# A change to a kernel

A Trainium2 kernel in raw Bass. Each change is traced through the code before it is run; then its result is given, and at the end why.

## The inputs

From the reference program:

~~~python
kernel_name = 'mk_adj_preln_d2_adj_512_ff51d0'
_drawn_inputs = setup_inputs
def setup_inputs(seed: int = 0):
    np.random.seed(seed)
    _w = jnp.asarray
    def _rec_inputs():
        import jax
        import jax.numpy as jnp
        _gk = jax.random.key(seed)
        x = -0.000125 + 0.9999 * jax.random.normal(jax.random.fold_in(_gk, 1), (16, 1024, 512), jnp.float32)
        _a = jax.random.bernoulli(jax.random.fold_in(_gk, 2), 0.03125, (1024, 1024))
        _af = _a.astype(jnp.float32)
        adj = _af
        return x, adj
    x, adj = _rec_inputs()
    def _L0_gnn_setup():
        import jax, jax.numpy as jnp
        import numpy as np
        ALPHA = 0.2
        key = jax.random.key(seed)
        k0, k1, k2, k3 = jax.random.split(key, 4)
        B, N, C, F = (64, 1024, 512, 512)
        x = jax.random.normal(k0, (B, N, C), dtype=jnp.float32)
        W = jax.random.normal(k1, (C, F), dtype=jnp.float32) * (1.414 / np.sqrt(C + F))
        a = jax.random.normal(k2, (2 * F, 1), dtype=jnp.float32) * (1.414 / np.sqrt(2 * F + 1))
        beta = jnp.ones((1,), dtype=jnp.float32)
        mask = (jax.random.uniform(k3, (N, N)) < 0.3).astype(jnp.float32)
        return {'x': x, 'W': W, 'a': a, 'beta': beta, 'mask': mask}
    _L0_gnn_all = _L0_gnn_setup()
    _L0_gnn_in = {k: v for k, v in _L0_gnn_all.items() if k in ('W', 'a', 'beta', )}
    del _L0_gnn_all
    def _L1_gnn_setup():
        import jax, jax.numpy as jnp
        import numpy as np
        B, N, D, O = (8, 4096, 512, 512)
        key = jax.random.key(seed)
        k1, k2, k3, k4 = jax.random.split(key, 4)
        x = jax.random.normal(k1, (B, N, D), dtype=jnp.float32)
        adj = jax.random.uniform(k2, (N, N), dtype=jnp.float32)
        weight = jax.random.normal(k3, (D, O), dtype=jnp.float32) * 0.02
        bias = jax.random.normal(k4, (O,), dtype=jnp.float32) * 0.02
        return {'x': x, 'adj': adj, 'weight': weight, 'bias': bias}
    _L1_gnn_all = _L1_gnn_setup()
    _L1_gnn_in = {k: v for k, v in _L1_gnn_all.items() if k in ('weight', 'bias', )}
    del _L1_gnn_all
    return {
        "x": x,
        "adj": adj,
        "L0_gnn_W": _L0_gnn_in["W"],
        "L0_gnn_a": _L0_gnn_in["a"],
        "L0_gnn_beta": _L0_gnn_in["beta"],
        "L1_gnn_weight": _L1_gnn_in["weight"],
        "L1_gnn_bias": _L1_gnn_in["bias"],
    }
def setup_inputs(seed=0):
    import zlib
    import numpy as np
    out = dict(_drawn_inputs(seed))
    spreads = {}
    factors = {'L0_gnn_a': 8.0, 'L1_gnn_bias': 8.0}
    for name, (base, spread) in spreads.items():
        noise = np.random.default_rng([zlib.crc32(name.encode()), seed]).standard_normal(out[name].shape)
        drawn = base * np.exp(spread * noise) if base else spread * noise
        out[name] = jnp.asarray(drawn.astype(out[name].dtype))
    for name, factor in factors.items():
        out[name] = (out[name] * factor).astype(out[name].dtype)
    return out
~~~

## The kernel

This version passes the check below. Parts that the changes do not touch are left out, as marked.

~~~python
from contextlib import ExitStack
import concourse.bass as bass
from concourse import mybir
F32 = mybir.dt.float32
F16 = mybir.dt.float16
I32 = mybir.dt.int32
ALU = mybir.AluOpType
ACT = mybir.ActivationFunctionType
AX = mybir.AxisListType
ABSMAX = bass.bass_isa.ReduceOp.absmax
P = 128
SLOTS = 32
STAGES = 3
EPS = 1e-5
SLOPE = 0.2
HUGE = 3.0e38
TINY = 1.0e-30
# ... lines 18 to 30 stand in the diff
BLOCKS = [("att", 0, 1), ("y", 0, 2), ("y", 1, 2), ("out", 0, 2), ("gw", 0, 1), ("att", 1, 1), ("out", 1, 2), ("gw", 1, 1)]
def tile_at(times, time):
    return times.index(time) if time in times else None
def tiles_at(times, time):
    return [n for n, t in enumerate(times) if t == time]
class Batch:
    def __init__(self, pair, offset):
        self.pair, self.offset = pair, offset
        self.number = 2 * pair + offset
        self.parity = offset % 2
    def count(self, per_batch, done):
# ... lines 42 to 47 stand in the diff
def two_layers(nc, x, adj, W, a, beta, weight, bias, out):
    B, N, C = x.shape
    T = N // P
    K = C // P
    HALF = N // 2
    TH = T // 2
# ... lines 54 to 64 stand in the diff
        for r in (B, B + 1):
            iteration(edge(r), edge(r - 1))
    with ExitStack() as ctx:
        def sb(name, shape, dt):
            return ctx.enter_context(nc.sbuf_tensor(name, shape, dt))
        def sem(name):
            return ctx.enter_context(nc.semaphore(name))
        ident = sb("ident", [P, P], F32)
# ... lines 73 to 78 stand in the diff
        pow2 = sb("pow2", [P, 5], F32)
        inv2 = sb("inv2", [P, 5], F32)
        scale = sb("scale", [P, 7], F32)
        w_scale, w2_scale, adj_scale, p_scale, g_scale, z_scale, o_scale = (scale[:, k:k + 1] for k in range(7))
        inexact = sb("inexact", [P, 1], I32)
        v_cols = sb("v_cols", [P, 2 * K], F32)
        v_rows = sb("v_rows", [P, 2, C], F32)
        bias_rows = sb("bias_rows", [P, C], F32)
        w_hi = sb("w_hi", [P, K, C], F16)
        w_lo = sb("w_lo", [P, K, C], F16)
        w2_hi = sb("w2_hi", [P, K, C], F16)
        w2_lo = sb("w2_lo", [P, K, C], F16)
        adjT_hi = sb("adjT_hi", [P, T, N], F16)
        adjT_lo = sb("adjT_lo", [P, T, N], F16)
# ... lines 93 to 105 left out
        adj_in = sb("adj_in", [P, 2, N], F32)
        probs = sb("probs", [P, 2, N], F32)
# ... lines 108 to 113 left out
        rows_hi = sb("rows_hi", [P, 2, N], F16)
        rows_lo = sb("rows_lo", [P, 2, N], F16)
        PT = sb("PT", [P, 2, T, N], F16)
        PT_hi, PT_lo = PT[:, 0], PT[:, 1]
        gT_hi = sb("gT_hi", [P, K, HALF], F16)
        gT_lo = sb("gT_lo", [P, K, HALF], F16)
        elu = sb("elu", [P, 2, C], F32)
        x1 = sb("x1", [P, T, C], F32)
        stats1 = sb("stats1", [P, T, 6], F32)
        mean1 = sb("mean1", [P, T, 2], F32)
        var1 = sb("var1", [P, T], F32)
        rstd1 = sb("rstd1", [P, T], F32)
        shift1 = sb("shift1", [P, T], F32)
        h1 = sb("h1", [P, 2, C], F32)
        h1_hi = sb("h1_hi", [P, T, C], F16)
# ... lines 129 to 139 stand in the diff
        w2_loaded = sem("w2_loaded")
# ... lines 141 to 159 stand in the diff
        x_reloaded = [sem(f"x_reloaded{k}") for k in range(T)]
        stored = [sem(f"stored{k}") for k in range(T)]
        stats0_taken = sem("stats0_taken")
        mean0_ready = sem("mean0_ready")
        var0_ready = sem("var0_ready")
        rstd0_ready = sem("rstd0_ready")
        shift0_ready = sem("shift0_ready")
        h0_ready = sem("h0_ready")
# ... lines 168 to 175 left out
        masked_ready = sem("masked_ready")
# ... lines 177 to 203 left out
        yT_hi_ready = sem("yT_hi_ready")
# ... lines 205 to 208 left out
        def wait_apart(eng, *waits):
            waits = [(sem, value if isinstance(value, int) else eng.to_reg(value)) for sem, value in waits]
            eng.wait_ge(consts_ready, 4)
            for sem, value in waits:
                at_least(eng, sem, value)
        block = ctx.enter_context(nc.Block())
        @block.sync
        def _(sp):
            sp.dma_start(W_in.rearrange("p (k c) -> p k c", k=K), W.rearrange("(k p) c -> p k c", p=P)).then_inc(w_loaded, 16)
# ... lines 218 to 227 stand in the diff
                for n in tiles_at(OUT, time):
                    sp.wait_ge(result_ready, b.count(T, n + 1))
# ... lines 230 to 237 stand in the diff
                                   (att_done, b.count(T, TH * (n // TH + 1) - T)))
                    for rows, turned in ((rows_hi, PT_hi), (rows_lo, PT_lo)):
                        sp.dma_start_transpose(turned[:, :, n * P:(n + 1) * P], rows[:, n % 2, :])\
                            .then_inc(rows_turned[n % 2], 16)
                for n in tiles_at(LOAD_X, time):
                    at_least(sp, h0_ready, b.count(T, n + 1 - 4))
# ... lines 244 to 256 stand in the diff
        @block.gpsimd
        def _(pool):
            pool.memset(ident[:, :], 0.0).then_inc(consts_ready, 1)
            pool.memset(ones[:, :], 1.0).then_inc(consts_ready, 1)
            pool.memset(minus_half[:, :], -0.5).then_inc(consts_ready, 1)
            pool.wait_ge(consts_ready, 1)
            pool.affine_select(out=ident[:, :], in_=ident[:, :], compare_op=ALU.not_equal, fill=1.0, base=0,
                               pattern=[[-1, P]], channel_multiplier=1).then_inc(consts_ready, 1)
            pool.wait_ge(consts_ready, 4)
            pool.wait_ge(v_cols_ready, 2 * K)
# ... lines 267 to 278 stand in the diff
                                   ALU.mult, ALU.add).then_inc(var_sem, 1)
                pool.wait_ge(var_sem, b.count(T, n + 1))
                pool.tensor_tensor(rstd[:, n:n + 1], var[:, n:n + 1], minus_half[:, :], ALU.pow).then_inc(rstd_sem, 1)
                wait_apart(pool, (rstd_sem, b.count(T, n + 1)))
                pool.tensor_scalar(shift[:, n:n + 1], mean[:, n, 0:1], rstd[:, n:n + 1], -1.0,
                                   ALU.mult, ALU.mult).then_inc(shift_sem, 1)
            def step(b, time):
                for n in tiles_at([t + 1 for t in GW], time):
                    norm_scale(b, n, mean1_ready, mean1, var1_ready, var1, rstd1_ready, rstd1, shift1_ready, shift1)
                for n in tiles_at([t + 1 for t in PRE], time):
                    wait_apart(pool, (masked_ready, b.count(T, n + 1)))
                    pool.tensor_scalar(minus_top[:, n:n + 1], top[:, n:n + 1], -1.0, None, ALU.mult)\
                        .then_inc(minus_top_ready, 1)
                for n in tiles_at([t + 2 for t in PRE], time):
                    wait_apart(pool, (exp_ready, b.count(T, n + 1)),
                                     (diag_added, b.count(T, n + 1 - T)))
                    pool.tensor_scalar(beta_denom[:, n:n + 1], denom[:, b.parity, n:n + 1], betas[:, 0:1], None, ALU.mult)\
# ... lines 296 to 302 stand in the diff
                        .then_inc(s2_diag_ready, 1)
                for n in tiles_at([t + 3 for t in GW], time):
                    pool.wait_ge(h1_hi_ready, b.count(T, n + 1))
                    pool.tensor_tensor(h1_lo[:, n, :], h1[:, n % 2, :], h1_hi[:, n, :], ALU.subtract)\
                        .then_inc(h1_lo_ready, 1)
                for n in tiles_at([t + 5 for t in GW], time):
                    pool.tensor_tensor(x1[:, n, :], x1[:, n, :], bias_rows[:, :], ALU.add).then_inc(x1_bias_ready, 1)
                for n in tiles_at([t + 2 for t in LN0], time):
                    pool.wait_ge(h0_hi_ready, b.count(T, n + 1))
                    at_least(pool, att_done, b.count(T, -T))
                    pool.tensor_tensor(h0_lo[:, b.parity, n, :], h0[:, n % 2, :], h0_hi[:, b.parity, n, :], ALU.subtract)\
                        .then_inc(h0_lo_ready, 1)
            def group(b, time):
                for n in tiles_at(GW, time):
# ... lines 317 to 326 stand in the diff
        @block.scalar
# ... lines 328 to 338 stand in the diff
                    at_least(act, rows_turned[n % 2], b.count(128, 32 * (n // 2)))
                    act.activation(rows_hi[:, n % 2, :], probs[:, n % 2, :], ACT.Copy, scale=p_scale)\
                        .then_inc(rows_hi_ready, 1)
                for n in tiles_at([t + 2 for t in PRE], time):
                    act.wait_ge(minus_top_ready, b.count(T, n + 1))
                    act.activation(probs[:, n % 2, :], probs[:, n % 2, :], ACT.Exp, bias=minus_top[:, n:n + 1],
                                   accum_out=denom[:, b.parity, n:n + 1]).then_inc(exp_ready, 1)
                for n in tiles_at([t + 3 for t in GW], time):
                    act.wait_ge(h1_ready, b.count(T, n + 1))
                    act.activation(h1_hi[:, n, :], h1[:, n % 2, :], ACT.Copy).then_inc(h1_hi_ready, 1)
                for n in tiles_at([t + 2 for t in GW], time):
                    act.wait_ge(shift1_ready, b.count(T, n + 1))
                    at_least(act, h1_lo_ready, b.count(T, n + 1 - 2))
                    act.activation(h1[:, n % 2, :], x1[:, n, :], ACT.Relu, bias=shift1[:, n:n + 1],
                                   scale=rstd1[:, n:n + 1]).then_inc(h1_ready, 1)
                for n in tiles_at([t + 2 for t in LN0], time):
                    act.wait_ge(h0_ready, b.count(T, n + 1))
                    at_least(act, att_done, b.count(T, -T))
                    act.activation(h0_hi[:, b.parity, n, :], h0[:, n % 2, :], ACT.Copy).then_inc(h0_hi_ready, 1)
                for n in tiles_at([t + 1 for t in LN0], time):
                    act.wait_ge(shift0_ready, b.count(T, n + 1))
                    at_least(act, h0_lo_ready, b.count(T, n + 1 - 2))
                    at_least(act, s2_ready, b.count(T, n + 1 - 2))
                    act.activation(h0[:, n % 2, :], x_in[:, n % 4, :], ACT.Relu, bias=shift0[:, n:n + 1],
                                   scale=rstd0[:, n:n + 1]).then_inc(h0_ready, 1)
# ... lines 364 to 371 stand in the diff
                for n in tiles_at(ATT, time):
                    half, c = divmod(n, K)
                    act.wait_ge(att_done, b.count(T, n + 1))
                    act.activation(gT_hi[:, c, :], sums[c][:, :], ACT.Copy, scale=g_scale).then_inc(gT_hi_ready, 1)
                for n in tiles_at(GW, time):
                    act.wait_ge(gw_done, b.count(T, n + 1))
                    act.wait_ge(z_rows_ready, b.count(1, 1))
                    at_least(act, x1_ready, b.count(T, n + 1 - 2))
                    act.activation(elu[:, n % 2, :], sums[n % 4][:, :], ACT.Exp, scale=z_rows[:, b.parity, n:n + 1])\
                        .then_inc(elu_exp_ready, 1)
                for n in tiles_at(Y, time):
# ... lines 383 to 393 stand in the diff
        @block.vector
        def _(dve):
            dve.wait_ge(w_loaded, 16)
            dve.wait_ge(a_loaded, 32)
            for k in range(2 * K):
                if k >= 1:
# ... lines 400 to 452 stand in the diff
                    dve.scalar_tensor_tensor(rows_lo[:, n % 2, :], probs[:, n % 2, :], p_scale, rows_hi[:, n % 2, :],
                                             ALU.mult, ALU.subtract).then_inc(rows_lo_ready, 1)
                for n in tiles_at([t + 3 for t in PRE], time):
                    own = probs[:, n % 2, n * P:(n + 1) * P]
                    dve.wait_ge(beta_denom_ready, b.count(T, n + 1))
                    dve.scalar_tensor_tensor(own, ident[:, :], beta_denom[:, n:n + 1], own, ALU.mult, ALU.add)\
                        .then_inc(diag_added, 1)
                if time == RECIP:
                    dve.wait_ge(exp_ready, b.count(T, T))
                    at_least(dve, z_rows_ready, b.count(1, 0))
                    dve.reciprocal(inv_denom[:, :], denom[:, b.parity, :]).then_inc(inv_denom_ready, 1)
                    dve.wait_ge(inv_denom_ready, b.count(1, 1))
                    dve.tensor_scalar(z_rows[:, b.parity, :], inv_denom[:, :], z_scale, None, ALU.mult).then_inc(z_rows_ready, 1)
                for n in tiles_at([t + 1 for t in GW], time):
                    dve.wait_ge(x1_ready, b.count(T, n + 1))
                    dve.bn_stats(stats1[:, n, :], x1[:, n, :]).then_inc(stats1_taken, 1)
                    wait_apart(dve, (stats1_taken, b.count(T, n + 1)))
                    dve.bn_aggr(mean1[:, n, :], stats1[:, n, :]).then_inc(mean1_ready, 1)
                for n in tiles_at([t + 1 for t in PRE], time):
                    own = probs[:, n % 2, :]
                    dve.wait_ge(scores_ready, b.count(T, n + 1))
                    dve.scalar_tensor_tensor(own, own, SLOPE, own, ALU.mult, ALU.max).then_inc(leaky_ready, 1)
                    wait_apart(dve, (leaky_ready, b.count(T, n + 1)),
                                    (adj_loaded[n % 2], b.count(64, 16 * (n // 2 + 1))))
                    dve.tensor_tensor_reduce(own, own, adj_in[:, n % 2, :], 1.0, -HUGE, ALU.mult, ALU.max, top[:, n:n + 1])\
                        .then_inc(masked_ready, 1)
                for n in tiles_at([t + 2 for t in LN0], time):
                    dve.wait_ge(h0_ready, b.count(T, n + 1))
                    at_least(dve, s2_ready, b.count(T, n))
                    dve.tensor_tensor_reduce(junk[:, :], h0[:, n % 2, :], v_rows[:, 0, :], 1.0, 0.0, ALU.mult, ALU.add,
                                             s1[:, b.parity, n:n + 1]).then_inc(s1_ready, 1)
                    dve.wait_ge(s1_ready, b.count(T, n + 1))
                    dve.tensor_tensor_reduce(junk[:, :], h0[:, n % 2, :], v_rows[:, 1, :], 1.0, 0.0, ALU.mult, ALU.add,
                                             s2[:, n:n + 1]).then_inc(s2_ready, 1)
                for n in tiles_at(LN0, time):
# ... lines 488 to 491 left out
            def group(b, time):
                for n in tiles_at(ATT, time):
                    c = n % K
                    dve.wait_ge(gT_hi_ready, b.count(T, n + 1))
                    dve.scalar_tensor_tensor(gT_lo[:, c, :], sums[c][:, :], g_scale, gT_hi[:, c, :], ALU.mult, ALU.subtract)\
                        .then_inc(gT_lo_ready, 1)
                for n in tiles_at(GW, time):
                    own = elu[:, n % 2, :]
                    dve.wait_ge(elu_exp_ready, b.count(T, n + 1))
                    dve.tensor_scalar(own, own, 1.0, -1.0, ALU.min, ALU.add).then_inc(elu_low_ready, 1)
                    dve.wait_ge(elu_low_ready, b.count(T, n + 1))
                    dve.scalar_tensor_tensor(own, sums[n % 4][:, :], z_rows[:, b.parity, n:n + 1], own, ALU.mult, ALU.max)\
                        .then_inc(elu_ready, 1)
# ... lines 505 to 511 stand in the diff
                    dve.wait_ge(out_done, b.count(T, n + 1))
                    dve.wait_ge(x1_bias_ready, b.count(T, n + 1))
                    dve.scalar_tensor_tensor(x1[:, n, :], sums[n % 4][:, :], o_scale, x1[:, n, :], ALU.mult, ALU.add)\
                        .then_inc(result_ready, 1)
            def iteration(batches, _):
# ... lines 517 to 522 stand in the diff
        @block.tensor
# ... lines 524 to 549 stand in the diff
                    present = batches if back <= k else last_batches
                    if stage in present:
                        at_least(pe, emptied[kind], present[stage].count(T, TH * half + i + 1))
                        return
            def products(bank, pairs):
                for j, (stationary, moving) in enumerate(pairs):
                    last = pe.matmul(bank, stationary, moving, start=(j == 0), stop=(j == len(pairs) - 1))
                return last
            def group(b, time, batches, last_batches):
                bank_free((time % SLOTS) // TH, time % TH, batches, last_batches)
                for n in tiles_at(ATT, time):
                    half, c = divmod(n, K)
                    cols, rows = slice(c * P, (c + 1) * P), slice(half * HALF, (half + 1) * HALF)
                    if c == 0:
                        for turned in rows_turned:
                            pe.wait_ge(turned, b.count(128, 64 * (half + 1)))
                        pe.wait_ge(h0_lo_ready, b.count(T, T))
                    products(sums[c][:, :], [
                        pair for j in range(T) for pair in (
                            (h0_hi[:, b.parity, j, cols], PT_hi[:, j, rows]),
                            (h0_hi[:, b.parity, j, cols], PT_lo[:, j, rows]),
                            (h0_lo[:, b.parity, j, cols], PT_hi[:, j, rows]))
# ... lines 572 to 577 stand in the diff
                            (gT_hi[:, c, rows], w_hi[:, c, :]),
                            (gT_hi[:, c, rows], w_lo[:, c, :]),
                            (gT_lo[:, c, rows], w_hi[:, c, :]))
                    ]).then_inc(gw_done, 1)
                for n in tiles_at(Y, time):
                    half, d = divmod(n, K)
                    cols, rows = slice(d * P, (d + 1) * P), slice(half * HALF, (half + 1) * HALF)
                    if n == 0:
# ... lines 586 to 592 stand in the diff
                        pe.matmul(bank, h1_hi[:, j, cols], adjT_hi[:, j, rows], start=False, stop=False)
                    for j in range(T):
                        last = pe.matmul(bank, h1_lo[:, j, cols], adjT_hi[:, j, rows], start=False, stop=(j == T - 1))
                    last.then_inc(y_done, 1)
                for n in tiles_at(OUT, time):
                    rows = slice(n * P, (n + 1) * P)
                    pe.wait_ge(yT_lo_ready, b.count(T, TH * (n // TH + 1)))
                    products(sums[n % 4][:, :], [
                        pair for d in range(K) for pair in (
                            (yT_hi[:, d, rows], w2_hi[:, d, :]),
                            (yT_hi[:, d, rows], w2_lo[:, d, :]),
# ... lines 604 to 613 stand in the diff
                    for stage in batches:
                        time = SLOTS * stage + slot
                        if time in ATT + GW + Y + OUT:
# ... lines 617 to 623 stand in the diff
    import numpy as _np
    import concourse.bacc as _bacc
    from concourse import mybir as _mybir
    from concourse.bass_utils import run_bass_kernel_spmd as _run
    nc = _bacc.Bacc("TRN2", target_bir_lowering=False, num_devices=1, dynamic_dma_scratch_size=1024)
    arrays, args = {}, []
    for name in _INS:
        a = _np.ascontiguousarray(inputs[name])
        arrays[f"in_{name}_dram"] = a
        args.append(nc.dram_tensor(f"in_{name}_dram", a.shape, _mybir.dt.from_np(a.dtype), kind="ExternalInput").ap())
    for i, (shape, dtype) in enumerate(_OUTS):
        dt = _mybir.dt.from_np(_np.dtype(dtype))
        args.append(nc.dram_tensor(f"out_{i}_dram", shape, dt, kind="ExternalOutput").ap())
# ... lines 637 to 639 left out
~~~

## The check

Each version is built for the chip and then run in the instruction-level simulator with its race detector on. The run must end, and the outputs must be finite and agree with the reference within bounds. A version can fail by a data race, a semaphore race, a deadlock, NaN or inf, wrong values, a read of memory that it has not written, or a refusal by the build. The simulator fills memory that was never written with NaN and refuses most reads of bytes that still belong to an earlier tile.

## Change 1, to the kernel above

~~~diff
--- before.py
+++ after.py
@@ -18,13 +18,21 @@
 EXPONENT = 0x7F800000
 H_SCALE = 2.0 ** 11
 TOP = 2.0 ** 14
+Y_SCALE = 2.0 ** 10
 LN0 = [0, 1, 2, 4, 6, 8, 10, 11]
+SPREAD = [6, 7, 8, 10, 12, 14, 16, 17]
 PRE = [17, 19, 22, 25, 32, 35, 38, 41]
 RECIP = PRE[7] + 4
 ATT = [32, 33, 34, 35, 52, 53, 54, 55]
 GW = [48, 49, 50, 51, 60, 61, 62, 63]
 Y = [68, 69, 70, 71, 72, 73, 74, 75]
 OUT = [76, 77, 78, 79, 88, 89, 90, 91]
+SUM_ADJ = [0, 1, 2, 3, 4, 5, 6, 7]
+SUM_W = [1, 5]
+SCALES = 13
+SPLIT = [29, 37]
+PARTS = [t + 2 for t in PRE]
+INEXACT = PARTS[7] + 3
 LOAD_X = [0, 0, 0, 0] + [t + 2 for t in LN0[:4]]
 LOAD_ADJ = [8, 11] + [t + 2 for t in PRE[:6]]
 RELOAD_X = [t - SLOTS + 1 for t in OUT]
@@ -42,6 +50,9 @@
         return (2 * per_batch) * self.pair + (per_batch * self.offset + done)
     def before(self):
         return Batch(self.pair, self.offset - 1)
+    @property
+    def first(self):
+        return isinstance(self.number, int) and self.number == 0
 def at_least(eng, sem, value):
     if not isinstance(value, int) or value > 0:
         eng.wait_ge(sem, value)
@@ -54,11 +65,13 @@
     assert (T, K, W.shape[1], weight.shape[1]) == (8, 4, C, C)
     def live(pair, r):
         return {s: Batch(pair, r - s) for s in range(STAGES)}
-    def run(eng, iteration):
+    def run(eng, iteration, before_loop=None):
         def edge(r):
             return {s: b for s, b in live(0, r).items() if 0 <= b.offset < B}
         for r in range(2):
             iteration(edge(r), edge(r - 1))
+        if before_loop:
+            before_loop()
         with eng.Fori(0, (B - 2) // 2) as pair:
             for r in (2, 3):
                 iteration(live(pair, r), live(pair, r - 1))
@@ -73,6 +86,8 @@
         ones = sb("ones", [P, P], F32)
         minus_half = sb("minus_half", [P, 1], F32)
         betas = sb("betas", [P, 1], F32)
+        adj_sums = sb("adj_sums", [P, T], F32)
+        low_sums = sb("low_sums", [P, T], F32)
         peak = sb("peak", [P, 4], F32)
         peaks = sb("peaks", [P, 4], F32)
         bound = sb("bound", [P, 5], F32)
@@ -129,11 +144,13 @@
         h1_lo = sb("h1_lo", [P, T, C], F16)
         yT_hi = sb("yT_hi", [P, K, N], F16)
         yT_lo = sb("yT_lo", [P, K, N], F16)
-        W_in = probs[:, :, :].rearrange("p u n -> p (u n)")
-        w2_in = x1[:, 0:K, :].rearrange("p k c -> p (k c)")
+        W_in = x1[:, 0:K, :].rearrange("p k c -> p (k c)")
+        w2_in = x1[:, K:2 * K, :].rearrange("p k c -> p (k c)")
         a_rows = h1
-        v_diag = adj_in[:, 0, :].rearrange("p (k i) -> p k i", k=2 * K)
-        adj_all = PT[:, :, :, :].rearrange("p l t n -> p (l t n)").bitcast(F32).rearrange("p (t n) -> p t n", t=T)
+        v_diag = rows_hi[:, :, :].rearrange("p u n -> p (u n)").bitcast(F32).rearrange("p (k i) -> p k i", k=2 * K)
+        abs_w = probs[:, :, :].rearrange("p u n -> p (u n)")
+        adj_rows_hi, adj_rows_lo = (yT[:, :, :] for yT in (yT_hi, yT_lo))
+        abs_low = h1_lo[:, :, :].rearrange("p (k u) c -> p k (u c)", k=4)
         s2_rows = [ctx.enter_context(nc.psum_tensor(f"s2_rows{k}", [P, N], F32)) for k in range(2)]
         sums = [ctx.enter_context(nc.psum_tensor(f"sums{k}", [P, C], F32)) for k in range(4)]
         w_loaded = sem("w_loaded")
@@ -141,19 +158,23 @@
         a_loaded = sem("a_loaded")
         bias_loaded = sem("bias_loaded")
         beta_loaded = sem("beta_loaded")
-        adj_all_loaded = sem("adj_all_loaded")
         consts_ready = sem("consts_ready")
         v_cols_ready = sem("v_cols_ready")
         v_diag_ready = sem("v_diag_ready")
         v_spread = sem("v_spread")
         v_rows_ready = sem("v_rows_ready")
+        w_summed = sem("w_summed")
+        sum_loaded = [sem(f"sum_loaded{k}") for k in range(2)]
+        adj_summed = sem("adj_summed")
         peak_ready = sem("peak_ready")
         peaks_ready = sem("peaks_ready")
         scale_step = sem("scale_step")
+        w_hi_ready = sem("w_hi_ready")
         w_split = sem("w_split")
-        adj_turned = sem("adj_turned")
-        adjT_hi_ready = sem("adjT_hi_ready")
-        adjT_lo_ready = sem("adjT_lo_ready")
+        adj_hi_ready = sem("adj_hi_ready")
+        adj_lo_ready = sem("adj_lo_ready")
+        low_summed = sem("low_summed")
+        adj_turned = [sem(f"adj_turned{k}") for k in range(4)]
         inexact_ready = sem("inexact_ready")
         x_loaded = [sem(f"x_loaded{k}") for k in range(4)]
         adj_loaded = [sem(f"adj_loaded{k}") for k in range(2)]
@@ -218,10 +239,6 @@
             for k in range(2):
                 sp.dma_start(a_rows[:, k, :], a[k * C:(k + 1) * C, 0].partition_broadcast(P)).then_inc(a_loaded, 16)
             sp.dma_start(betas[:, :], beta.partition_broadcast(P)).then_inc(beta_loaded, 16)
-            for t in range(T):
-                sp.dma_start(adj_all[:, t, :], adj[t * P:(t + 1) * P, :]).then_inc(adj_all_loaded, 16)
-            sp.dma_start(w2_in.rearrange("p (k c) -> p k c", k=K), weight.rearrange("(k p) c -> p k c", p=P)).then_inc(w2_loaded, 16)
-            sp.dma_start(bias_rows[:, :], bias.partition_broadcast(P)).then_inc(bias_loaded, 16)
             def tile_of(tensor, b, n):
                 return tensor[bass.ds(b.number, 1), n * P:(n + 1) * P, :].rearrange("o p c -> (o p) c")
             def step(b, time):
@@ -230,8 +247,8 @@
                     sp.dma_start(tile_of(out, b, n), x1[:, n, :]).then_inc(stored[n], 16)
                 for n in tiles_at(RELOAD_X, time):
                     at_least(sp, stored[n], b.count(16, 0))
-                    if b.offset == 0:
-                        sp.wait_ge(w_split, 4)
+                    if b.first:
+                        sp.wait_ge(w_split, 1 + n // K)
                     sp.dma_start(x1[:, n, :], tile_of(x, b, n)).then_inc(x_reloaded[n], 16)
                 for n in tiles_at([t + 5 for t in PRE], time):
                     wait_apart(sp, (rows_lo_ready, b.count(T, n + 1)),
@@ -244,13 +261,32 @@
                     sp.dma_start(x_in[:, n % 4, :], tile_of(x, b, n)).then_inc(x_loaded[n % 4], 16)
                 for n in tiles_at(LOAD_ADJ, time):
                     at_least(sp, masked_ready, b.count(T, n + 1 - 2))
-                    if b.offset == 0 and n == 0:
-                        sp.wait_ge(v_spread, 1)
+                    if b.first and n == 0:
+                        sp.wait_ge(adj_summed, T)
+                    elif b.first and n >= 2:
+                        sp.wait_ge(adj_lo_ready, n + 1 - 2)
                     sp.dma_start(adj_in[:, n % 2, :], adj[n * P:(n + 1) * P, :]).then_inc(adj_loaded[n % 2], 16)
+            def setup(time):
+                for n in tiles_at(SUM_ADJ, time):
+                    if n >= 2:
+                        sp.wait_ge(adj_summed, n + 1 - 2)
+                    sp.dma_start(adj_in[:, n % 2, :], adj[n * P:(n + 1) * P, :]).then_inc(sum_loaded[n % 2], 16)
+                if time == SUM_W[1] - 3:
+                    sp.dma_start(w2_in.rearrange("p (k c) -> p k c", k=K), weight.rearrange("(k p) c -> p k c", p=P))\
+                        .then_inc(w2_loaded, 16)
+                if time == SUM_W[1]:
+                    sp.dma_start(bias_rows[:, :], bias.partition_broadcast(P)).then_inc(bias_loaded, 16)
+                for n in tiles_at([t + 1 for t in PARTS], time):
+                    sp.wait_ge(adj_lo_ready, n + 1)
+                    for rows, turned in ((adj_rows_hi, adjT_hi), (adj_rows_lo, adjT_lo)):
+                        sp.dma_start_transpose(turned[:, :, n * P:(n + 1) * P], rows[:, n % 4, :])\
+                            .then_inc(adj_turned[n % 4], 16)
             def iteration(batches, _):
                 for slot in range(SLOTS):
                     for stage in sorted(batches, reverse=True):
                         step(batches[stage], SLOTS * stage + slot)
+                        if batches[stage].first:
+                            setup(SLOTS * stage + slot)
             run(sp, iteration)
             for n in range(T):
                 sp.wait_ge(stored[n], 16 * B)
@@ -267,12 +303,7 @@
             for k in range(2 * K):
                 pool.tensor_scalar(v_diag[:, k, :], ident[:, :], v_cols[:, k:k + 1], None, ALU.mult)\
                     .then_inc(v_diag_ready, 1)
-            pool.wait_ge(peak_ready, 3)
-            pool.partition_all_reduce(peaks[:, 0:3], peak[:, 0:3], P, ABSMAX).then_inc(peaks_ready, 1)
-            pool.wait_ge(peak_ready, 4)
-            pool.partition_all_reduce(peaks[:, 3:4], peak[:, 3:4], P, ABSMAX).then_inc(peaks_ready, 1)
             pool.wait_ge(beta_loaded, 16)
-            pool.wait_ge(bias_loaded, 16)
             def norm_scale(b, n, mean_sem, mean, var_sem, var, rstd_sem, rstd, shift_sem, shift):
                 wait_apart(pool, (mean_sem, b.count(T, n + 1)))
                 pool.tensor_scalar(var[:, n:n + 1], mean[:, n, 1:2], H_SCALE ** -2, EPS * H_SCALE ** -2,
@@ -296,7 +327,7 @@
                         .then_inc(beta_denom_ready, 1)
                 for n in tiles_at(LN0, time):
                     norm_scale(b, n, mean0_ready, mean0, var0_ready, var0, rstd0_ready, rstd0, shift0_ready, shift0)
-                for n in tiles_at([t + 3 for t in LN0], time):
+                for n in tiles_at([t - 1 for t in SPREAD], time):
                     wait_apart(pool, (s2_ready, b.count(T, n + 1)),
                                      (s2_spread, b.count(T, n + 1 - 2)))
                     pool.tensor_scalar(s2_diag[:, n % 2, :], ident[:, :], s2[:, n:n + 1], None, ALU.mult)\
@@ -317,10 +348,21 @@
                     pool.wait_ge(elu_ready, b.count(T, n + 1))
                     pool.wait_ge(x_reloaded[n], b.count(16, 16))
                     pool.tensor_tensor(x1[:, n, :], x1[:, n, :], elu[:, n % 2, :], ALU.add).then_inc(x1_ready, 1)
+            def setup(time):
+                if time == SCALES - 1:
+                    pool.wait_ge(w_summed, 2)
+                    pool.wait_ge(peak_ready, 1)
+                    pool.partition_all_reduce(peaks[:, 0:3], peak[:, 0:3], P, ABSMAX).then_inc(peaks_ready, 1)
+                    pool.wait_ge(bias_loaded, 16)
+                if time == INEXACT:
+                    pool.wait_ge(peak_ready, 2)
+                    pool.partition_all_reduce(peaks[:, 3:4], peak[:, 3:4], P, ABSMAX).then_inc(peaks_ready, 1)
             def iteration(batches, _):
                 for slot in range(SLOTS):
                     for stage in sorted(batches, reverse=True):
                         step(batches[stage], SLOTS * stage + slot)
+                        if batches[stage].first:
+                            setup(SLOTS * stage + slot)
                     for stage in batches:
                         group(batches[stage], SLOTS * stage + slot)
             run(pool, iteration)
@@ -328,11 +370,33 @@
         def _(act):
             act.wait_ge(v_spread, 1)
             act.activation(v_rows[:, :, :].rearrange("p k c -> p (k c)"), s2_rows[0][:, :], ACT.Copy).then_inc(v_rows_ready, 1)
-            act.wait_ge(scale_step, 13)
-            for t in range(T):
-                act.wait_ge(adj_turned, t + 1)
-                act.activation(adjT_hi[:, :, t * P:(t + 1) * P], s2_rows[(t + 1) % 2][:, :].rearrange("p (t i) -> p t i", t=T),
-                               ACT.Copy, scale=adj_scale).then_inc(adjT_hi_ready, 1)
+            def setup(time):
+                for n in tiles_at(SUM_ADJ, time):
+                    act.wait_ge(sum_loaded[n % 2], 16 * (n // 2 + 1))
+                    act.activation(adj_in[:, n % 2, :], adj_in[:, n % 2, :], ACT.Abs, accum_out=adj_sums[:, n:n + 1])\
+                        .then_inc(adj_summed, 1)
+                for k in tiles_at(SUM_W, time):
+                    act.wait_ge((w_loaded, w2_loaded)[k], 16)
+                    if k == 1:
+                        act.wait_ge(w_summed, 1)
+                    act.activation(abs_w, (W_in, w2_in)[k], ACT.Abs, accum_out=peak[:, k:k + 1]).then_inc(w_summed, 1)
+                if time == SCALES:
+                    act.wait_ge(scale_step, 13)
+                for k in tiles_at(SPLIT, time):
+                    act.activation((w_hi, w2_hi)[k][:, :, :].rearrange("p k c -> p (k c)"), (W_in, w2_in)[k], ACT.Copy,
+                                   scale=(w_scale, w2_scale)[k]).then_inc(w_hi_ready, 1)
+                for n in tiles_at(PARTS, time):
+                    act.wait_ge(adj_loaded[n % 2], 16 * (n // 2 + 1))
+                    if n >= 4:
+                        act.wait_ge(adj_turned[n % 4], 32)
+                    act.activation(adj_rows_hi[:, n % 4, :], adj_in[:, n % 2, :], ACT.Copy, scale=adj_scale)\
+                        .then_inc(adj_hi_ready, 1)
+                for n in tiles_at([t + 1 for t in PARTS], time):
+                    act.wait_ge(adj_lo_ready, n + 1)
+                    if n >= 4:
+                        act.wait_ge(low_summed, n + 1 - 4)
+                    act.activation(abs_low[:, n % 4, :], adj_rows_lo[:, n % 4, :], ACT.Abs, accum_out=low_sums[:, n:n + 1])\
+                        .then_inc(low_summed, 1)
             def step(b, time):
                 for n in tiles_at([t + 4 for t in PRE], time):
                     act.wait_ge(diag_added, b.count(T, n + 1))
@@ -364,8 +428,8 @@
                 for n in tiles_at(PRE, time):
                     act.wait_ge(s2_spread, b.count(T, T))
                     at_least(act, rows_lo_ready, b.count(T, n + 1 - 2))
-                    if b.offset == 0:
-                        act.wait_ge(w_split, 2)
+                    if b.first and n == 0:
+                        act.wait_ge(w_summed, 2)
                     act.activation(probs[:, n % 2, :], s2_rows[b.parity][:, :], ACT.Identity, bias=s1[:, b.parity, n:n + 1])\
                         .then_inc(scores_ready, 1)
             def group(b, time):
@@ -383,11 +447,13 @@
                     half, d = divmod(n, K)
                     act.wait_ge(y_done, b.count(T, n + 1))
                     act.activation(yT_hi[:, d, half * HALF:(half + 1) * HALF], sums[d][:, :], ACT.Copy,
-                                   scale=1.0 / (TOP * H_SCALE)).then_inc(yT_hi_ready, 1)
+                                   scale=Y_SCALE / (TOP * H_SCALE)).then_inc(yT_hi_ready, 1)
             def iteration(batches, _):
                 for slot in range(SLOTS):
                     for stage in sorted(batches, reverse=True):
                         step(batches[stage], SLOTS * stage + slot)
+                        if batches[stage].first:
+                            setup(SLOTS * stage + slot)
                     for stage in batches:
                         group(batches[stage], SLOTS * stage + slot)
             run(act, iteration)
@@ -400,53 +466,54 @@
                     dve.wait_ge(v_cols_ready, k)
                 dve.tensor_tensor_reduce(junk[:, :], W_in[:, (k % K) * C:(k % K + 1) * C], a_rows[:, k // K, :],
                                          1.0 / H_SCALE, 0.0, ALU.mult, ALU.add, v_cols[:, k:k + 1]).then_inc(v_cols_ready, 1)
-            dve.tensor_reduce(peak[:, 0:1], W_in, AX.X, ALU.max, apply_absolute_value=True).then_inc(peak_ready, 1)
-            dve.wait_ge(w2_loaded, 16)
-            dve.tensor_reduce(peak[:, 1:2], w2_in, AX.X, ALU.max, apply_absolute_value=True).then_inc(peak_ready, 1)
-            dve.wait_ge(adj_all_loaded, 16 * T)
-            dve.tensor_reduce(peak[:, 2:3], adj_all.rearrange("p t n -> p (t n)"), AX.X, ALU.max,
-                              apply_absolute_value=True).then_inc(peak_ready, 1)
-            dve.wait_ge(beta_loaded, 16)
-            dve.scalar_tensor_tensor(bound[:, 4:5], betas[:, :], -1.0, betas[:, :], ALU.mult, ALU.max).then_inc(scale_step, 1)
-            dve.wait_ge(scale_step, 1)
-            dve.tensor_scalar(bound[:, 3:4], bound[:, 4:5], float(N), 1.0, ALU.mult, ALU.add).then_inc(scale_step, 1)
-            dve.wait_ge(scale_step, 2)
-            dve.tensor_scalar(bound[:, 4:5], bound[:, 4:5], 1.0, None, ALU.add).then_inc(scale_step, 1)
-            dve.wait_ge(peaks_ready, 1)
-            dve.tensor_scalar(bound[:, 0:3], peaks[:, 0:3], TINY, None, ALU.max).then_inc(scale_step, 1)
-            dve.wait_ge(scale_step, 4)
-            dve.tensor_scalar(pow2[:, :].bitcast(I32), bound[:, :].bitcast(I32), EXPONENT, None, ALU.bitwise_and)\
-                .then_inc(scale_step, 1)
-            dve.wait_ge(scale_step, 5)
-            dve.reciprocal(inv2[:, :], pow2[:, :]).then_inc(scale_step, 1)
-            dve.wait_ge(scale_step, 6)
-            dve.tensor_scalar(scale[:, 0:4], inv2[:, 0:4], TOP, None, ALU.mult).then_inc(scale_step, 1)
-            dve.tensor_scalar(bound[:, 0:1], pow2[:, 3:4], 1.0 / (H_SCALE * TOP), None, ALU.mult).then_inc(scale_step, 1)
-            dve.tensor_scalar(bound[:, 1:2], pow2[:, 4:5], 1.0 / TOP, None, ALU.mult).then_inc(scale_step, 1)
-            dve.tensor_scalar(bound[:, 2:3], pow2[:, 2:3], 1.0 / TOP, None, ALU.mult).then_inc(scale_step, 1)
-            dve.wait_ge(scale_step, 10)
-            dve.tensor_tensor(g_scale, bound[:, 0:1], inv2[:, 4:5], ALU.mult).then_inc(scale_step, 1)
-            dve.tensor_tensor(z_scale, bound[:, 1:2], pow2[:, 0:1], ALU.mult).then_inc(scale_step, 1)
-            dve.tensor_tensor(o_scale, bound[:, 2:3], pow2[:, 1:2], ALU.mult).then_inc(scale_step, 1)
-            dve.wait_ge(scale_step, 13)
-            for step_at, (whole, factor, hi, lo) in enumerate([(W_in, w_scale, w_hi, w_lo), (w2_in, w2_scale, w2_hi, w2_lo)]):
-                dve.tensor_scalar(whole, whole, factor, None, ALU.mult).then_inc(scale_step, 1)
-                dve.wait_ge(scale_step, 14 + step_at)
-                dve.tensor_copy(hi[:, :, :].rearrange("p k c -> p (k c)"), whole).then_inc(w_split, 1)
-                dve.wait_ge(w_split, 2 * step_at + 1)
-                dve.tensor_tensor(lo[:, :, :].rearrange("p k c -> p (k c)"), whole, hi[:, :, :].rearrange("p k c -> p (k c)"),
-                                  ALU.subtract).then_inc(w_split, 1)
-            for t in range(T):
-                dve.wait_ge(adjT_hi_ready, t + 1)
-                dve.scalar_tensor_tensor(adjT_lo[:, :, t * P:(t + 1) * P], s2_rows[(t + 1) % 2][:, :].rearrange("p (t i) -> p t i", t=T),
-                                         adj_scale, adjT_hi[:, :, t * P:(t + 1) * P], ALU.mult, ALU.subtract)\
-                    .then_inc(adjT_lo_ready, 1)
-            dve.wait_ge(adjT_lo_ready, T)
-            dve.tensor_reduce(peak[:, 3:4], adjT_lo[:, :, :].rearrange("p t n -> p (t n)"), AX.X, ALU.max,
-                              apply_absolute_value=True).then_inc(peak_ready, 1)
-            dve.wait_ge(peaks_ready, 2)
-            dve.tensor_scalar(inexact[:, :], peaks[:, 3:4], 0.0, None, ALU.is_gt).then_inc(inexact_ready, 1)
-            dve.wait_ge(v_rows_ready, 1)
+            def scales():
+                dve.wait_ge(beta_loaded, 16)
+                dve.scalar_tensor_tensor(bound[:, 4:5], betas[:, :], -1.0, betas[:, :], ALU.mult, ALU.max).then_inc(scale_step, 1)
+                dve.wait_ge(scale_step, 1)
+                dve.tensor_scalar(bound[:, 3:4], bound[:, 4:5], float(N), 1.0, ALU.mult, ALU.add).then_inc(scale_step, 1)
+                dve.wait_ge(scale_step, 2)
+                dve.tensor_scalar(bound[:, 4:5], bound[:, 4:5], 1.0, None, ALU.add).then_inc(scale_step, 1)
+                dve.wait_ge(peaks_ready, 1)
+                dve.tensor_scalar(bound[:, 0:3], peaks[:, 0:3], TINY, None, ALU.max).then_inc(scale_step, 1)
+                dve.wait_ge(scale_step, 4)
+                dve.tensor_scalar(pow2[:, :].bitcast(I32), bound[:, :].bitcast(I32), EXPONENT, None, ALU.bitwise_and)\
+                    .then_inc(scale_step, 1)
+                dve.wait_ge(scale_step, 5)
+                dve.reciprocal(inv2[:, :], pow2[:, :]).then_inc(scale_step, 1)
+                dve.wait_ge(scale_step, 6)
+                dve.tensor_scalar(scale[:, 0:4], inv2[:, 0:4], TOP, None, ALU.mult).then_inc(scale_step, 1)
+                dve.tensor_scalar(bound[:, 0:1], pow2[:, 3:4], 1.0 / (H_SCALE * TOP), None, ALU.mult).then_inc(scale_step, 1)
+                dve.tensor_scalar(bound[:, 1:2], pow2[:, 4:5], 1.0 / TOP, None, ALU.mult).then_inc(scale_step, 1)
+                dve.tensor_scalar(bound[:, 2:3], pow2[:, 2:3], 1.0 / (TOP * Y_SCALE), None, ALU.mult).then_inc(scale_step, 1)
+                dve.wait_ge(scale_step, 10)
+                dve.tensor_tensor(g_scale, bound[:, 0:1], inv2[:, 4:5], ALU.mult).then_inc(scale_step, 1)
+                dve.tensor_tensor(z_scale, bound[:, 1:2], pow2[:, 0:1], ALU.mult).then_inc(scale_step, 1)
+                dve.tensor_tensor(o_scale, bound[:, 2:3], pow2[:, 1:2], ALU.mult).then_inc(scale_step, 1)
+                dve.wait_ge(scale_step, 13)
+            def setup(time):
+                if time == LN0[0] + 1:
+                    dve.wait_ge(v_rows_ready, 1)
+                if time == SCALES - 2:
+                    dve.wait_ge(adj_summed, T)
+                    dve.tensor_reduce(peak[:, 2:3], adj_sums[:, :], AX.X, ALU.max).then_inc(peak_ready, 1)
+                if time == SCALES:
+                    scales()
+                for k in tiles_at(SPLIT, time):
+                    hi, lo = ((w_hi, w_lo), (w2_hi, w2_lo))[k]
+                    dve.wait_ge(w_hi_ready, k + 1)
+                    dve.scalar_tensor_tensor(lo[:, :, :].rearrange("p k c -> p (k c)"), (W_in, w2_in)[k], (w_scale, w2_scale)[k],
+                                             hi[:, :, :].rearrange("p k c -> p (k c)"), ALU.mult, ALU.subtract).then_inc(w_split, 1)
+                for n in tiles_at(PARTS, time):
+                    dve.wait_ge(adj_hi_ready, n + 1)
+                    if n >= 4:
+                        dve.wait_ge(low_summed, n + 1 - 4)
+                    dve.scalar_tensor_tensor(adj_rows_lo[:, n % 4, :], adj_in[:, n % 2, :], adj_scale, adj_rows_hi[:, n % 4, :],
+                                             ALU.mult, ALU.subtract).then_inc(adj_lo_ready, 1)
+                if time == INEXACT:
+                    dve.wait_ge(low_summed, T)
+                    dve.tensor_reduce(peak[:, 3:4], low_sums[:, :], AX.X, ALU.max).then_inc(peak_ready, 1)
+                    dve.wait_ge(peaks_ready, 2)
+                    dve.tensor_scalar(inexact[:, :], peaks[:, 3:4], 0.0, None, ALU.is_gt).then_inc(inexact_ready, 1)
             def step(b, time):
                 for n in tiles_at([t + 4 for t in PRE], time):
                     dve.wait_ge(rows_hi_ready, b.count(T, n + 1))
@@ -505,7 +572,7 @@
                 for n in tiles_at(Y, time):
                     half, d = divmod(n, K)
                     dve.wait_ge(yT_hi_ready, b.count(T, n + 1))
-                    dve.scalar_tensor_tensor(yT_lo[:, d, half * HALF:(half + 1) * HALF], sums[d][:, :], 1.0 / (TOP * H_SCALE),
+                    dve.scalar_tensor_tensor(yT_lo[:, d, half * HALF:(half + 1) * HALF], sums[d][:, :], Y_SCALE / (TOP * H_SCALE),
                                              yT_hi[:, d, half * HALF:(half + 1) * HALF], ALU.mult, ALU.subtract)\
                         .then_inc(yT_lo_ready, 1)
                 for n in tiles_at(OUT, time):
@@ -517,6 +584,8 @@
                 for slot in range(SLOTS):
                     for stage in sorted(batches, reverse=True):
                         step(batches[stage], SLOTS * stage + slot)
+                        if batches[stage].first:
+                            setup(SLOTS * stage + slot)
                     for stage in batches:
                         group(batches[stage], SLOTS * stage + slot)
             run(dve, iteration)
@@ -524,26 +593,18 @@
         def _(pe):
             def spread(into, k, diag):
                 return pe.matmul(into[:, k * P:(k + 1) * P], ones[:, :], diag, start=True, stop=True)
-            def turn(rows, into, sem_done):
-                for k in range(T):
-                    last = pe.transpose(into[:, k * P:(k + 1) * P], rows[:, k * P:(k + 1) * P], ident[:, :])
-                last.then_inc(sem_done, 1)
             pe.wait_ge(v_diag_ready, 2 * K)
             pe.wait_ge(consts_ready, 4)
             for k in range(2 * K):
                 last = spread(s2_rows[0], k, v_diag[:, k, :])
             last.then_inc(v_spread, 1)
-            pe.wait_ge(adj_all_loaded, 16 * T)
-            for t in range(T):
-                if t >= 2:
-                    pe.wait_ge(adjT_lo_ready, t - 1)
-                elif t == 1:
-                    pe.wait_ge(v_rows_ready, 1)
-                turn(adj_all[:, t, :], s2_rows[(t + 1) % 2], adj_turned)
-            pe.wait_ge(inexact_ready, 1)
-            adj_has_low = pe.value_load(inexact[0:1, 0:1], min_val=0, max_val=1)
-            pe.wait_ge(w_split, 4)
-            pe.wait_ge(adjT_lo_ready, T)
+            low = []
+            def before_loop():
+                pe.wait_ge(w_split, 2)
+                for turned in adj_turned:
+                    pe.wait_ge(turned, 64)
+                pe.wait_ge(inexact_ready, 1)
+                low.append(pe.value_load(inexact[0:1, 0:1], min_val=0, max_val=1))
             def bank_free(k, i, batches, last_batches):
                 for back in range(1, len(BLOCKS)):
                     kind, half, stage = BLOCKS[k - back]
@@ -572,6 +633,8 @@
                     ]).then_inc(att_done, 1)
                 for n in tiles_at(GW, time):
                     rows = slice((n % TH) * P, (n % TH + 1) * P)
+                    if b.first and n == 0:
+                        pe.wait_ge(w_split, 1)
                     pe.wait_ge(gT_lo_ready, b.count(T, TH * (n // TH + 1)))
                     products(sums[n % 4][:, :], [
                         pair for c in range(K) for pair in (
@@ -586,7 +649,7 @@
                         pe.wait_ge(h1_lo_ready, b.count(T, T))
                     bank = sums[d][:, :]
                     pe.matmul(bank, h1_hi[:, 0, cols], adjT_hi[:, 0, rows], start=True, stop=False)
-                    with pe.If(adj_has_low > 0):
+                    with pe.If(low[0] > 0):
                         for j in range(T):
                             pe.matmul(bank, h1_hi[:, j, cols], adjT_lo[:, j, rows], start=False, stop=False)
                     for j in range(1, T):
@@ -604,10 +667,12 @@
                             (yT_lo[:, d, rows], w2_hi[:, d, :]))
                     ]).then_inc(out_done, 1)
             def step(b, time):
-                for n in tiles_at([t + 4 for t in LN0], time):
+                for n in tiles_at(SPREAD, time):
                     pe.wait_ge(s2_diag_ready, b.count(T, n + 1))
                     if n == 0:
                         at_least(pe, scores_ready, b.count(T, -T))
+                        if b.first:
+                            pe.wait_ge(v_rows_ready, 1)
                     spread(s2_rows[b.parity], n, s2_diag[:, n % 2, :]).then_inc(s2_spread, 1)
             def iteration(batches, last_batches):
                 for slot in range(SLOTS):
@@ -617,7 +682,7 @@
                             group(batches[stage], time, batches, last_batches)
                     for stage in sorted(batches, reverse=True):
                         step(batches[stage], SLOTS * stage + slot)
-            run(pe, iteration)
+            run(pe, iteration, before_loop)
 _INS = ["x", "adj", "L0_gnn_W", "L0_gnn_a", "L0_gnn_beta", "L1_gnn_weight", "L1_gnn_bias"]
 _OUTS = [((16, 1024, 512), "float32")]
 def kernel(**inputs):
~~~

### Trace

1. Hunks, in order.
- Constants: adds `Y_SCALE`, `SPREAD`, `SUM_ADJ`, `SUM_W`, `SCALES` = 13, `SPLIT` = [29,37], `PARTS` = [19,21,24,27,34,37,40,43], `INEXACT` = 46.
- `Batch.first`; `run(..., before_loop)`.
- New `adj_sums`, `low_sums` (32 bytes each).
- Aliases: `W_in`, `w2_in` to the halves of `x1`; `v_diag` to `rows_hi`; `abs_w` to `probs`; `adj_rows_hi/lo` to `yT_hi/lo`; `abs_low` to `h1_lo`.
- Semaphores: `w_summed`, `sum_loaded`, `adj_summed`, `w_hi_ready`, `adj_hi_ready`, `adj_lo_ready`, `low_summed`, `adj_turned[4]`.
- Sync: bulk adj load removed; new waits in `RELOAD_X` and `LOAD_ADJ`; `setup`.
- Pool: reductions move to `setup`; s2 diagonals move to `SPREAD` - 1.
- Scalar: Abs sums, splits, adj high rows; `yT_hi` scale.
- Vector: `scales()`, splits, adj low rows; `yT_lo` scale.
- Tensor: transposes removed, `before_loop`, `SPREAD`, `low[0]`.

2. When does `setup` run? `first` needs `isinstance(self.number, int) and self.number == 0`. Iteration r=0 gives batch 0 times 0..31, and r=1 gives it times 32..63. In the loop `pair` is a register. The latest setup time is 46, so every setup part is issued. `low` is appended in `before_loop`, and Y starts at 68, inside the loop, so `low[0]` exists.

3. Aliases. `rows_hi` holds 2048 fp16 = 4096 bytes = 1024 fp32, exactly 8 x 128 for `v_diag`. Its next write is scalar at time 21, after that engine waited `v_spread`. `abs_w` is written at times 1 and 5; the first `probs` write at 17 waits `w_summed` 2. `W_in` is read last by the split at 29, and the reload of tile 0 at 45 waits `w_split` 1. `w2_in` is split at 37, and tile 4 at 57 waits 2. `a_rows` keeps its alias `h1`, first written at time 50.

4. Could startup deadlock? Sync time 2: tile 4 of x waits `h0_ready` 1, which scalar gives at time 1. Sync time 3 waits 2, given at scalar time 2, which needs `sum_loaded` only through n=1. Sync time 4 waits 3, given at scalar time 3 after sum n=2, whose load was issued at sync time 2. Sync time 6 waits 4, given at scalar time 5. The `w2_in` load is issued at sync time 2 and used by scalar at 5. Vector at 11 waits `adj_summed` 8 (scalar time 7), pool at 12 waits `peak_ready` 1, and vector at 13 waits `peaks_ready` 1. The increments in `scales()` come to 13, which scalar waits for at time 13. No cycle.

5. Does the later spread stall? Pool makes diagonals at [5,6,7,9,11,13,15,16]. `s2_ready` comes from vector at [2,3,4,6,8,10,12,13]. Tile 7 wants `s2_spread` 6, given at PE time 14. PE spreads tile 7 at 17, after its group at slot 17, whose bank was emptied by the `out` block at slot 13. Scalar PRE[0] is a step at slot 17, ahead of its own group, so it does not hold PE. The first spread waits `v_rows_ready` 1 before overwriting `s2_rows[0]`. This closes.

6. Scales. Row sums of adj are near 32, so `adj_scale` is about 512 and 0/1 entries stay exact in fp16. W against its row sum of about 72 gives entries near 10 after scaling; high plus low holds them well. yT is bounded by about 2 x 22.6 x 1024 = 46,300, below the fp16 maximum. `o_scale` divides by `TOP * Y_SCALE`, which cancels `Y_SCALE` in `yT`. Values close.

7. Reuse of `adj_rows` slots. For n=4 scalar waits `adj_turned[0]` 32, which is both transposes of n=0, before writing; vector follows through `adj_hi_ready`. Vector and scalar wait `low_summed` n-3 for the low row and its Abs output. Final counts are 64, the value in `before_loop`. Y writes into `yT` come after `y_done`, which follows PE's waits for 64. The transposes share the one sync queue.

8. `adj_in` within batch 0. Sum loads n>=2 wait `adj_summed`. Real load 0 at time 8 waits `adj_summed` 8. Load 2 at time 19 waits `masked_ready` 1 and `adj_lo_ready` 1; vector gives the latter at 19. Load 7 at time 37 waits `adj_lo_ready` 6, vector time 37. Every batch 0 overwrite is guarded against the new readers.

9. Question: who guards the overwrite of batch 0's last two adj tiles? Tile 6 sits in `adj_in[:, 0]`. Its mask read is on vector at PRE[6]+1 = 39. The new readers come later, at `PARTS[6]` = 40: `act.activation(adj_rows_hi[:, n % 4, :], adj_in[:, n % 2, :], ...)`, then vector's `scalar_tensor_tensor(... adj_in[:, n % 2, :] ...)`. Time 40 of batch 0 is slot 8 of r=1. At that slot sync also runs batch 1 time 8, `LOAD_ADJ` n=0, into the same `adj_in[:, 0]`. Its wait is `masked_ready` >= `b.count(T, n + 1 - 2)` = 8 - 1 = 7, met at vector time 39. Both branches adding waits, `if b.first and n == 0` and `elif b.first and n >= 2`, need batch 0; batch 1 has number 1, so neither is emitted.

10. Can another sync wait order it? Earlier in slot 8 sync handles batch 0 time 40: `rows_lo_ready` 6 for PRE tile 5, produced by vector at time 39. The sync `setup` waits on `adj_lo_ready` fall at PARTS+1 = [...,38,41,44]; 38 covers only count 6, and 41 comes after the load is issued. Batch 1's x loads at slots 2..6 wait for `h0_ready`, which scalar gives no later than slot 5. None implies `adj_hi_ready` 7 or `adj_lo_ready` 7. The DMA write is therefore unordered with both reads of tile 6. Scalar's wait `adj_loaded[0]` >= 64 is already met by tile 6 and does not hold off the new load.

11. The same for tile 7: batch 1 load n=1 at slot 11 waits `masked_ready` 8 (vector time 42), while `PARTS[7]` = 43 reads `adj_in[:, 1]` in slot 11. Sync passed `adj_lo_ready` 7 at 41, not 8; the wait for 8 is at 44. A second race. Were the DMA to land early, adjT would also get the wrong rows.

12. Remaining: `h1_lo` is written by pool at 51, after pool time 46 waited `peak_ready` 2, which follows `low_summed` 8. The `s2` overwrite by the next batch follows scalar's wait for `s2_spread` T through `h0_ready`. Both close.

13. Forecast: the first fault met is batch 1's load of adj tile 0 over `adj_in[:, 0]`, with the split of batch 0's tile 6 still free to read it. No printed wait orders the pair on any schedule, so the race detector should report a data race. Wrong values would only be a consequence.

Verdict before the run: it fails with a data race (chance of passing: 4 in 100).

### Result

The version failed with a data race.

~~~text
RaceCondition: Single-core race (core 0)
READ(adj_in) without proper synchronization with prior op WRITE(adj_in) that updates adj_loaded0 to 80, but this READ only waited on adj_loaded0 >= 64. The prior op is SDMA packets on HWDGE queue of SP (qSPDynamicHW) engines 0,1,2,3,4,5,6,7,8,9,10,11,12,13,14,15 (#62 on engine 0).
Prior Instruction I-164 :  SP DMACopy wait:S[masked_ready]>=7 out=[dt.float32@adj_in_set:[[2048, 128], [1, 1024]]] in=[dt.float32@in_adj_dram_set:[[1024, 128], [1, 1024]]] queue=qSPDynamicHW mode=Copy oob_is_err=True cce_op=AluOpType.bypass single_packet=False ant_dge_precooked=True  update:S[adj_loaded0]+=16
Current Instruction I-2131 : ACT Activation wait:S[adj_turned2]>=32 out=[dt.float16@yT_hi_set+2048:[[4096, 128], [1, 1024]]] in=[dt.float32@adj_in_set:[[2048, 128], [1, 1024]], 0, dt.float32@scale_set+2:[[7, 128], [1, 1]], 0] func=ActivationFunctionType.Copy  update:S[adj_hi_ready]++1
~~~

## Trying a fix

Steps 9 to 11 found it. I-164 is batch 1's tile 0 load, waiting `masked_ready` 7 and taking `adj_loaded0` to 80; I-2131 is the `adj_rows_hi` copy of tile 6. Batch 1's first two loads need `adj_lo_ready` 7 and 8, which cover both readers.

~~~diff
--- before.py
+++ after.py
@@ -266,4 +266,6 @@
                     elif b.first and n >= 2:
                         sp.wait_ge(adj_lo_ready, n + 1 - 2)
+                    elif isinstance(b.number, int) and b.number == 1 and n < 2:
+                        sp.wait_ge(adj_lo_ready, T + n + 1 - 2)
                     sp.dma_start(adj_in[:, n % 2, :], adj[n * P:(n + 1) * P, :]).then_inc(adj_loaded[n % 2], 16)
             def setup(time):
~~~

Vector raises `adj_lo_ready` 7 and 8 at batch 0 times 40 and 43, after scalar's copies through `adj_hi_ready`, so each load follows both readers and their waits. Both counts need only tiles and transposes that sync issued earlier, so no cycle appears. Later loads follow on the same engine. The main risk is a fault in the scales, aliases or moved spreads that this race hid. Chance of passing: 84 in 100.

The patched version passed the check.

The check passed, so with both waits in place no race was reported on either half of `adj_in`, and the scales, aliases and moved spreads held in the simulator; the patched version was not run on a chip. The patch cures the fault: `adj_lo_ready` 7 and 8 follow the last readers. It gives up the unordered overlap of those two loads with the splits of tiles 6 and 7. The wait for 8 was not tested alone.

## Why change 1 failed

The rule is the message's own: a read must be ordered with any write to the same bytes, and a refill must therefore be ordered after every reader, not only after the first. Before the change the mask was the only reader of `adj_in` in the pipelined part, so `masked_ready` was a complete guard; the one-time split of adj read `s2_rows` ahead of the pipeline.

A chip would be exposed too: the Trainium skill's architecture page says engines synchronise only through semaphores, so the DMA could put rows of tile 0 where tile 6 is being split, giving a wrong `adjT_hi` (not run).

The trace in hindsight. The forecast was right. Steps 9 and 10 decided it, and the message confirms the pair and both values. The second race, in step 11, follows from the code but was not reported; the patched version orders it with the wait for `adj_lo_ready` 8. The pass of the patched version, which keeps the aliases, startup order, scales and slot times, agrees with what steps 3 to 8 concluded.

To carry over. When one-time setup work adds later readers to a buffer that a pipelined loop refills, check the first refills issued by the next batch as well as those of the batch that carries the setup; a guard keyed to the first batch misses them.
